# A change to a kernel

A Trainium2 kernel in raw Bass. Each change is traced through the code before it is run; then its result is given, and at the end why.

## The inputs

From the reference program:

~~~python
kernel_name = 'mk_macaron_d1_jaxref_r4_38c966'
~~~

The reference program's inputs, by name, type and shape:

~~~text
L0_attn_x: float32 [4, 512, 512]
L0_attn_w_in: float32 [2560, 512]
L0_attn_w_out: float32 [512, 512]
L0_ffn_switch_w: float32 [8, 262144]
L0_ffn_switch_b: float32 [8]
L0_ffn_w1: float32 [8, 32, 32]
L0_ffn_b1: float32 [8, 32]
L0_ffn_w2: float32 [8, 32, 32]
L0_ffn_b2: float32 [8, 32]
L0_ffn_w3: float32 [512, 512]
L0_ffn_b3: float32 [512]
~~~

## The kernel

This version passes the check below. Parts that the changes do not touch are left out, as marked.

~~~python
from contextlib import ExitStack
import concourse.bass as bass
from concourse import mybir
P = 128
ALU = mybir.AluOpType
ACT = mybir.ActivationFunctionType
AX = mybir.AxisListType
F32 = mybir.dt.float32
F32R = mybir.dt.float32r
BF16 = mybir.dt.bfloat16
B, S, D = 4, 512, 512
NT = S // P
KC = D // P
E, TOPK = 8, 2
HD = 32
HPC = P // HD
CHUNK = 64
ROLES = 5
GUARD = 1e-6
LN_EPS = 1e-5
RMS_EPS = 1.1920928955078125e-07
A_MIN, A_MAX = 0.6, 0.9995
TAKEN = -3e38
FB = HD + 1
JOB_Q, JOB_A, JOB_K, JOB_V, JOB_G = range(ROLES)
IN_JOBS = ROLES * KC
H_JOBS = TOPK * KC
class Steps:
    def __init__(self, eng, sem):
        self.eng, self.sem, self.base, self.n = eng, sem, 0, 0
    def mark(self, ins):
        self.n += 1
        ins.then_inc(self.sem, 1)
        return self.base + self.n
    def wait(self, value):
        self.eng.wait_ge(self.sem, value)
    def do(self, ins):
        self.wait(self.mark(ins))
def macaron_kernel(nc, x, w_in, w_out, switch_w, switch_b, w1, b1, w2, b2, w3, b3, out):
    x2_dram = nc.dram_tensor("x2_dram", (B, S, D), F32).ap()
    with ExitStack() as ctx:
        def sb(name, shape, dt=F32, into=ctx):
            return into.enter_context(nc.sbuf_tensor(name, shape, dt))
        def sem(name):
            return ctx.enter_context(nc.semaphore(name))
# ... lines 46 to 66 left out
        x1 = sb("x1", [P, NT, D])
# ... lines 68 to 73 left out
            xl = sb("xl", [P, KC, S], F32R, into=region)
# ... lines 75 to 107 left out
        x1p = sb("x1p", [P, NT, D])
# ... lines 109 to 119 left out
        stats = sb("stats", [P, NT, 6])
# ... lines 121 to 124 left out
        neg_half = sb("neg_half", [P, NT * HPC])
# ... lines 126 to 137 left out
        fence = sb("fence", [P, 1])
# ... lines 139 to 147 left out
        def is_late(f):
            return isinstance(f, int) and f >= B
        def ffn_set(f):
            return (late1 if f % 2 else late0) if is_late(f) else ffn0
        def xt_slot(f, c):
            return c if is_late(f) else c % 2
        def ffn_input(f):
            if isinstance(f, int) and f > B:
                return ((xa1, s_xa1, 16), (x1p, s_xa2, 16), (xa, s_xa, 16 * (B + 2)))[f - B - 1]
            return xa, s_xa, 16 * (f + 1)
        def hid_set(f, c):
            return hid1 if is_late(f) and c % 2 else hid0
        banks = [ctx.enter_context(nc.psum_tensor(f"bank{i}", [P, 512], F32)) for i in range(8)]
        in_bank = banks[0:4]
        t_bank = banks[4:6]
        o_bank = banks[6:8]
        s_small = sem("s_small")
        s_xr = [sem(f"s_xr{i}") for i in range(2)]
        SW_PARTS = [1, 1, 4, 4]
# ... lines 167 to 193 left out
        s_h = sem("s_h")
        s_gelu = sem("s_gelu")
        s_hh = sem("s_hh")
        s_hl = sem("s_hl")
        s_ob = sem("s_ob")
        s_obf = sem("s_obf")
        s_zh = sem("s_zh")
        s_zl = sem("s_zl")
# ... lines 202 to 204 left out
        s_t2 = sem("s_t2")
        s_t2a = sem("s_t2a")
        s_t2v = sem("s_t2v")
        s_in = sem("s_in")
        s_ina = sem("s_ina")
# ... lines 210 to 225 left out
        FIRST = ["O0", "O1", "O2", "O3", "W0", "W1", "W2", "W3"]
        ROW = ["A0", "A1", "O0", "O1", "O2", "A2", "O3", "W0", "W1", "W2", "W3", "A3"]
        row_base = len(FIRST)
        last_base = row_base + (B - 1) * len(ROW)
        late_base = last_base + NT
        def job_first(name):
            return FIRST.index(name)
        def job_row(b, name):
            return b * len(ROW) + (row_base + ROW.index(name))
        def job_last(name):
            return last_base + int(name[1])
        def job_late(f, name):
            n, r = int(name[1]), f - B
            if name[0] == "O":
                return late_base + (n if r == 0 else KC + 8 * (r - 1) + 2 * n + 1)
            return late_base + KC + (8 * r + 2 * n if r < B - 1 else 8 * (B - 1) + n)
        EVENTS = [(0, t, 0, B) for t in range(NT)]
        EVENTS += [(1, 0, 0, B - 1), (1, 1, 0, B - 1), (1, 0, B - 1, B), (1, 1, B - 1, B),
                   (1, 2, 0, B - 1), (1, 2, B - 1, B), (1, 3, 0, B - 1), (1, 3, B - 1, B)]
        def event(phase, t, whole):
            return 1 + max(n for n, (p, u, lo, hi) in enumerate(EVENTS) if (p, u) == (phase, t)
                           and (whole or lo == 0))
        def mm3(pe, res, a_hi, a_lo, b_hi, b_lo, start, stop):
            pe.matmul(res, a_hi, b_hi, start=start, stop=False)
            pe.matmul(res, a_hi, b_lo, start=False, stop=False)
            return pe.matmul(res, a_lo, b_hi, start=False, stop=stop)
        block = ctx.enter_context(nc.Block())
        @block.sync
        def _(sp):
            def row_of(src, f):
                return src[f].rearrange("(t p) d -> p t d", p=P)
            def chunk_load(src, t, rows):
                dst = xa if t % 2 == 0 else x1p
                sp.dma_start(dst[:, 0:rows], src[0:rows, t * P:(t + 1) * P, :].rearrange("b p d -> p b d")
                             ).then_inc(s_xr[t % 2], 16)
            def weight_load(t):
                n = E * D // SW_PARTS[t]
                src = switch_w[:, t].rearrange("p d e c -> p (d e c)")
                dst = route_w[:, t].rearrange("p d e c -> p (d e c)")
                for i in range(SW_PARTS[t]):
                    sp.dma_start(dst[:, i * n:(i + 1) * n], src[:, i * n:(i + 1) * n]).then_inc(s_sw[t][i], 16)
            def table_loads():
                for n, (w, bias) in enumerate(((w1, b1), (w2, b2))):
                    sp.dma_start(tab[n][:, 0:HD, :], w.partition_broadcast(HPC)).then_inc(s_small, 16)
                    sp.dma_start(tab[n][:, HD, :], bias.partition_broadcast(HPC)).then_inc(s_small, 16)
                sp.dma_start(b3_half[:], b3.partition_broadcast(P)).then_inc(s_small, 16)
                sp.dma_start(sw_bias[:], switch_b.partition_broadcast(P)).then_inc(s_small, 16)
# ... lines 273 to 290 left out
            def store_x2(b, t, src, job):
                sp.wait_ge(s_obf, job + 1)
                sp.dma_start(x2_dram[b, t * P:(t + 1) * P, :], src[:, t, :]).then_inc(s_x2, 16)
            with sp.Fori(0, B - 1) as b:
                sp.wait_ge(s_obf, b * len(ROW) + row_base)
                sp.dma_start(xa[:], row_of(x, b + 1)).then_inc(s_xa, 16)
                for t in range(NT):
                    store_x2(b, t, x1p, job_row(b, f"A{t}"))
            sp.wait_ge(s_x2, 16 * NT * (B - 1))
            sp.wait_ge(s_obf, last_base)
            chunk_load(x2_dram, 0, B - 1)
            chunk_load(x2_dram, 1, B - 1)
# ... lines 303 to 311 left out
            for t in range(NT):
                store_x2(B - 1, t, x1, job_last(f"A{t}"))
            sp.wait_ge(s_rn, event(1, 2, False))
            sp.dma_start(xa[:], row_of(x2_dram, 0)).then_inc(s_xa, 16)
            sp.wait_ge(s_rm, 2 * NT)
            sp.dma_start(xa1[:], row_of(x2_dram, 1)).then_inc(s_xa1, 16)
            sp.dma_start(x1p[:], row_of(x2_dram, 2)).then_inc(s_xa2, 16)
            for f in range(B, 2 * B):
                for t in range(NT):
                    sp.wait_ge(s_obf, job_late(f, f"W{t}") + 1)
                    sp.dma_start(out[f - B, t * P:(t + 1) * P, :], x1[:, t, :]).then_inc(s_out[t], 16)
                if f == B:
                    sp.wait_ge(s_x2, 16 * NT * B)
# ... lines 325 to 328 left out
        def _(pe):
            def route(phase):
                if phase == 1:
                    pe.wait_ge(s_obf, late_base - 1)
                for t in range(NT):
                    pe.wait_ge(s_rn, event(phase, t, True))
                    xn = xnw if t % 2 == 0 else xnr
                    for d in range(D // HD):
                        if d % (D // HD // SW_PARTS[t]) == 0:
                            pe.wait_ge(s_sw[t][d // (D // HD // SW_PARTS[t])], 16 * (phase + 1))
                        mm = pe.matmul(o_bank[0][:, 0:E * HD], xn[:, d * P:(d + 1) * P],
                                       route_w[:, t, d],
                                       start=(t == 0 and d == 0), stop=(t == NT - 1 and d == D // HD - 1))
                    mm.then_inc(s_rm, 1)
            def logits(phase):
                if phase == 1:
                    pe.wait_ge(s_obf, late_base)
                pe.wait_ge(s_mix, phase + 1)
                pe.matmul(o_bank[1][:, 0:B * E], ones[:], lmix[:].rearrange("p b e -> p (b e)"),
                          start=True, stop=True).then_inc(s_lg, 1)
            def t1(f, c, after_row, after_ffn):
                if c == 0:
                    pe.wait_ge(s_xn, NT * (f + 1))
                if c >= 2:
                    pe.wait_ge(s_t1e, KC * f + c - 1)
                elif after_row is not None:
                    pe.wait_ge(s_mse if c == 0 else s_qn, KC * (after_row + 1))
                elif after_ffn:
                    pe.wait_ge(s_t1e, KC * f - 1 + c)
                for t in range(NT):
                    tp = pe.transpose(t_bank[c % 2][:, t * P:(t + 1) * P],
                                      xnw[:, t * D + c * P:t * D + (c + 1) * P], ident[:])
                tp.then_inc(s_t1, 1)
            def hidden(f, c, after_row, after_ffn):
                use = ffn_set(f)
                if c == 0:
                    pe.wait_ge(s_sel[0], f + 1)
                pe.wait_ge(s_t1e, KC * f + c + 1)
                pe.wait_ge(s_xtl, KC * f + c + 1)
                for k in range(TOPK):
                    j = TOPK * c + k
                    if j >= 4:
                        pe.wait_ge(s_gelu, H_JOBS * f + j - 3)
                    elif after_row is not None:
                        pe.wait_ge(s_ina, IN_JOBS * after_row + 17 + j)
                        if j == 2:
                            pe.wait_ge(s_u, KC * (after_row + 1))
                    elif after_ffn:
                        pe.wait_ge(s_gelu, H_JOBS * f - 3 + j)
                    mm3(pe, in_bank[j % 4][:], use["w_hi"][0][:, k, :], use["w_lo"][0][:, k, :],
                        use["xt_hi"][:, xt_slot(f, c), :], use["xt_lo"][:, xt_slot(f, c), :], True, True).then_inc(s_h, 1)
            def bank_free(job, first=False):
                if not first:
                    pe.wait_ge(s_obf, job - 1)
            def experts_out(f, c, job, first=False):
                use = ffn_set(f)
                if c == 0:
                    pe.wait_ge(s_sel[1], f + 1)
                bank_free(job, first)
                _, hi, lo = hid_set(f, c)
                bank = o_bank[job_bank(job)]
                for k in range(TOPK):
                    pe.wait_ge(s_hl, H_JOBS * f + TOPK * c + k + 1)
                    mm = mm3(pe, bank[:], use["w_hi"][1][:, k, :], use["w_lo"][1][:, k, :], hi[:, k, :],
                             lo[:, k, :], k == 0, k == TOPK - 1)
                mm.then_inc(s_ob, 1)
            def project(t, job, a_hi, a_lo, w_hi, w_lo, chunks=range(KC), chunk_wait=lambda k: None):
                if chunks[0] == 0:
                    bank_free(job)
                tok = slice(t * P, (t + 1) * P)
                bank = o_bank[job_bank(job)]
                for k in chunks:
                    chunk_wait(k)
                    mm = mm3(pe, bank[:], a_hi[:, k, tok], a_lo[:, k, tok], w_hi[:, k, :], w_lo[:, k, :],
                             k == 0, k == KC - 1)
                if chunks[-1] == KC - 1:
                    mm.then_inc(s_ob, 1)
            def w3_tile(f, t, job):
                use = ffn_set(f)
                def z_ready(k):
                    if t == 0:
                        pe.wait_ge(s_zh, KC * f + k + 1)
                        pe.wait_ge(s_zl, KC * f + k + 1)
                project(t, job, use["z_hi"], use["z_lo"], w3_hi, w3_lo, chunk_wait=z_ready)
            def out_tile(b, t, job, chunks=range(KC)):
                if t == 0:
                    pe.wait_ge(s_yh, KC * b + chunks[-1] + 1)
                    pe.wait_ge(s_yl, KC * b + chunks[-1] + 1)
                project(t, job, y_hi, y_lo, wo_hi, wo_lo, chunks)
            def t2(b, t):
                pe.wait_ge(s_xn1, NT * b + t + 1)
                if t >= 2:
                    pe.wait_ge(s_t2a, NT * b + t - 1)
                    pe.wait_ge(s_t2v, NT * b + t - 1)
                for c in range(KC):
                    tp = pe.transpose(t_bank[t % 2][:, c * P:(c + 1) * P],
                                      xnw[:, t * D + c * P:t * D + (c + 1) * P], ident[:])
                tp.then_inc(s_t2, 1)
            def in_part(b, first):
                pe.wait_ge(s_t2a, NT * (b + 1))
                pe.wait_ge(s_t2v, NT * (b + 1))
                for c in range(KC):
                    if first:
                        pe.wait_ge(s_whi, 3 + c)
                        if c < 3:
                            pe.wait_ge(s_wlo, 1 + c)
                        else:
                            pe.wait_ge(s_wlp, 3)
                    for r in range(ROLES):
                        j = ROLES * c + r
                        bank = in_bank[j % 4]
                        if j < 4:
                            pe.wait_ge(s_gelu, H_JOBS * b + 5 + j)
                        else:
                            pe.wait_ge(s_ina, IN_JOBS * b + j - 3)
                            if (j - 4) % ROLES == JOB_V:
                                pe.wait_ge(s_u, KC * b + (j - 4) // ROLES + 1)
                        for k in range(KC):
                            pe.matmul(bank[:], win_hi[:, c, r, k, :], xh[:, k, :], start=(k == 0), stop=False)
                            pe.matmul(bank[:], win_hi[:, c, r, k, :], xl[:, k, :], start=False, stop=False)
                        for k in range(KC):
                            mm = pe.matmul(bank[:], win_lo[:, c, r, k, :], xbf[:, k, :], start=False,
                                           stop=(k == KC - 1))
                        mm.then_inc(s_in, 1)
                        if r == JOB_A:
                            pe.wait_ge(s_sq, KC * b + c + 1)
                            if c >= 1:
                                pe.wait_ge(s_mse, KC * b + c)
                            for t in range(NT):
                                mm = pe.matmul(t_bank[0][:, t * HPC:(t + 1) * HPC], q_sq[:, t * P:(t + 1) * P],
                                               head_of[:], start=True, stop=True)
                            mm.then_inc(s_ms, 1)
                        if r == (JOB_V if c == KC - 1 else JOB_G):
                            pe.wait_ge(s_rsw, KC * b + c + 1)
                            if c >= 1:
                                pe.wait_ge(s_qn, KC * b + c)
                            for t in range(NT):
                                mm = pe.transpose(t_bank[1][:, t * P:(t + 1) * P],
                                                  rs_wide[:, t].rearrange("p j c -> p (j c)"), ident[:])
                            mm.then_inc(s_rst, 1)
            def job_bank(job):
                return job_parity[0]
            job_parity = [0]
            def run(parity, fn, *args, **part):
                job_parity[0] = parity % 2
                fn(*args, **part)
            def row_end(b):
                f = b + 1
                def do(name, **part):
                    job, parity = job_row(b, name), row_base + ROW.index(name)
                    n = int(name[1])
                    if name[0] == "O":
                        run(parity, experts_out, f, n, job)
                    elif name[0] == "W":
                        run(parity, w3_tile, f, n, job)
                    else:
                        run(parity, out_tile, b, n, job, **part)
                for c in range(KC):
                    t1(f, c, b, False)
                    if c in (1, 2):
                        do(f"A{c - 1}", chunks=range(KC - 1))
                hidden(f, 0, b, False)
                hidden(f, 1, b, False)
                for name in ("A0", "A1"):
                    do(name, chunks=range(KC - 1, KC))
                do("O0")
                hidden(f, 2, b, False)
                do("O1")
                hidden(f, 3, b, False)
                for name in ROW[ROW.index("O2"):]:
                    if name == "W3":
                        t2(f, 0)
                    if name == "A3":
                        t2(f, 1)
                        t2(f, 2)
                    do(name)
                t2(f, 3)
            pe.wait_ge(s_pc, 1)
            route(0)
            for c in range(KC):
                t1(0, c, None, False)
            logits(0)
            hidden(0, 0, None, False)
            hidden(0, 1, None, False)
            for c in range(KC):
                run(c, experts_out, 0, c, job_first(f"O{c}"), c < 2)
                if c < 2:
                    hidden(0, c + 2, None, False)
            pe.wait_ge(s_whi, 1)
            pe.wait_ge(s_wlp, 1)
            for t in range(NT):
                if t == 3:
                    t2(0, 0)
                run(t, w3_tile, 0, t, job_first(f"W{t}"))
            for t in range(1, NT):
                t2(0, t)
            in_part(0, True)
            row_end(0)
            with pe.Fori(1, B - 1) as b:
                in_part(b, False)
                row_end(b)
            in_part(B - 1, False)
            for chunks in (range(KC - 1), range(KC - 1, KC)):
                for t in range(2):
                    run(last_base + t, out_tile, B - 1, t, job_last(f"A{t}"), chunks)
            for t in range(2, NT):
                run(last_base + t, out_tile, B - 1, t, job_last(f"A{t}"))
            route(1)
            for c in range(KC):
                t1(B, c, B - 1, False)
            logits(1)
            hidden(B, 0, B - 1, False)
            hidden(B, 1, B - 1, False)
            for f in range(B, 2 * B):
                for c in range(KC):
                    if f > B:
                        job = job_late(f - 1, f"W{c}")
                        run(job, w3_tile, f - 1, c, job)
                    run(job_late(f, f"O{c}"), experts_out, f, c, job_late(f, f"O{c}"))
                    if c < 2:
                        hidden(f, c + 2, B - 1, f > B)
                    if f + 1 < 2 * B:
                        if c in (1, 2):
                            t1(f + 1, 2 * c - 2, None, True)
                            t1(f + 1, 2 * c - 1, None, True)
                        if c == 3:
                            hidden(f + 1, 0, None, True)
                            hidden(f + 1, 1, None, True)
            for t in range(NT):
                job = job_late(2 * B - 1, f"W{t}")
                run(job, w3_tile, 2 * B - 1, t, job)
        @block.scalar
        def _(act):
            def route_exp(phase):
                act.wait_ge(s_sh, phase + 1)
                act.activation(probs[:], lg[:], ACT.Exp).then_inc(s_exp, 1)
            def t1_out(f, c):
                use = ffn_set(f)
                act.wait_ge(s_t1, KC * f + c + 1)
                if is_late(f) and f > B + 1:
                    if c == 0:
                        act.wait_ge(s_zl, KC * (f - 1))
                        act.wait_ge(s_h, H_JOBS * (f - 1))
                elif c == 0 and not (isinstance(f, int) and f in (0, B + 1)):
                    act.wait_ge(s_zl, KC * f)
                act.activation(use["xt"][:, c, :], t_bank[c % 2][:], ACT.Copy)
                act.activation(use["xt_hi"][:, xt_slot(f, c), :], t_bank[c % 2][:], ACT.Copy).then_inc(s_t1e, 1)
            def gelu(f, c):
                for k in range(TOPK):
                    act.wait_ge(s_h, H_JOBS * f + TOPK * c + k + 1)
                    if is_late(f) or not (isinstance(f, int) and f == 0 and c == 0):
                        bufs = 2 if is_late(f) else 1
                        act.wait_ge(s_hl, H_JOBS * f + TOPK * (c - bufs) + k + 1)
                    act.activation(hid_set(f, c)[0][:, k, :], in_bank[(TOPK * c + k) % 4][:], ACT.Gelu,
                                   bias=ffn_set(f)["sel"][0][:, k, HD:FB]).then_inc(s_gelu, 1)
            def hidden_hi(f, c, read_job):
                src, hi, _ = hid_set(f, c)
                if read_job is not None:
                    act.wait_ge(s_ob, read_job + 1)
                for k in range(TOPK):
                    act.wait_ge(s_gelu, H_JOBS * f + TOPK * c + k + 1)
                    act.activation(hi[:, k, :], src[:, k, :], ACT.Copy).then_inc(s_hh, 1)
            def z_out(f, c, job):
                act.wait_ge(s_obf, job + 1)
                if is_late(f) and f >= B + 2 and c == 0:
                    act.wait_ge(s_ob, job_late(f - 2, "W3") + 1)
                use = ffn_set(f)
                act.activation(use["z_hi"][:, c, :], use["xt"][:, c, :], ACT.Copy).then_inc(s_zh, 1)
            def ffn(f, job, begun=lambda: None, between=lambda: None):
                t1_out(f, 0)
                t1_out(f, 1)
                begun()
                gelu(f, 0)
                t1_out(f, 2)
                gelu(f, 1)
                t1_out(f, 3)
                between()
                gelu(f, 2)
                z_out(f, 0, job("O0"))
                gelu(f, 3)
                for c in range(1, KC):
                    z_out(f, c, job(f"O{c}"))
            def t2_out(b):
                for t in range(NT):
                    act.wait_ge(s_t2, NT * b + t + 1)
                    src = t_bank[t % 2][:].rearrange("p (c s) -> p c s", c=KC)
                    cols = slice(t * P, (t + 1) * P)
                    act.activation(xh[:, :, cols], src, ACT.Copy)
                    act.activation(xbf[:, :, cols], src, ACT.Copy).then_inc(s_t2a, 1)
            def y_out(b, c):
                act.wait_ge(s_y, KC * b + c + 1)
                act.activation(y_hi[:, c, :], yt[:], ACT.Copy).then_inc(s_yh, 1)
            def group(b, c):
                def bank(r):
                    act.wait_ge(s_in, IN_JOBS * b + ROLES * c + r + 1)
                    return in_bank[(ROLES * c + r) % 4][:]
                src = bank(JOB_Q)
                if c >= 1:
                    act.wait_ge(s_ms, KC * b + c)
                act.activation(q_sq[:], src, ACT.Square).then_inc(s_sq, 1)
                if c >= 1:
                    act.wait_ge(s_qm, KC * b + c)
                act.activation(qt[:], src, ACT.Copy).then_inc(s_ina, 1)
                src = bank(JOB_A)
                act.activation(decay[:], src, ACT.Sigmoid, bias=two[:]).then_inc(s_ina, 1)
                act.wait_ge(s_ms, KC * b + c + 1)
                if c >= 1:
                    act.wait_ge(s_rs, KC * b + c)
                act.activation(ms[:], t_bank[0][:, 0:NT * HPC], ACT.Identity, scale=1.0 / HD,
                               bias=rms_eps[:]).then_inc(s_mse, 1)
                src = bank(JOB_K)
                act.activation(kt[:], src, ACT.Tanh).then_inc(s_ina, 1)
                src = bank(JOB_V)
                if c >= 1:
                    act.wait_ge(s_y, KC * b + c)
                    y_out(b, c - 1)
                act.activation(vt[:], src, ACT.Copy).then_inc(s_ina, 1)
                src = bank(JOB_G)
                act.activation(gt[:], src, ACT.Sigmoid).then_inc(s_ina, 1)
            def attention(b):
                for c in range(KC):
                    group(b, c)
            def split_hi(i, dst, src):
                act.wait_ge(s_raw[i], 16)
                act.activation(dst, src, ACT.Copy).then_inc(s_whi, 1)
            def split_in(g):
                split_hi(2 + g, win_hi[:, g].rearrange("p r k n -> p (r k n)"), raw[:, (g + 2) % 3, :])
            def begun():
                w3_raw = raw[:, 0, 0:KC * D]
                act.wait_ge(s_raw[0], 16)
                act.activation(w3_raw, w3_raw, ACT.Copy, scale=0.5).then_inc(s_w3h, 1)
                route_exp(0)
                act.wait_ge(s_w3h, 1)
                split_hi(0, w3_hi[:].rearrange("p k n -> p (k n)"), w3_raw)
                split_hi(1, wo_hi[:].rearrange("p k n -> p (k n)"), raw[:, 1, 0:KC * D])
            act.wait_ge(s_small, 16 * 6)
            act.activation(b3_half[:], b3_half[:], ACT.Copy, scale=0.5).then_inc(s_b3, 1)
            act.wait_ge(s_pc, 1)
            ffn(0, job_first, begun, lambda: split_in(0))
            split_in(1)
            split_in(2)
            t2_out(0)
            split_in(3)
            act.wait_ge(s_wlo, 3)
            act.wait_ge(s_wlp, 3)
            with act.Fori(0, B - 1) as b:
                attention(b)
                ffn(b + 1, lambda name: job_row(b, name), lambda: y_out(b, KC - 1))
                t2_out(b + 1)
            attention(B - 1)
            y_out(B - 1, KC - 1)
            for c in range(KC):
                t1_out(B, c)
            route_exp(1)
            for c in range(2):
                gelu(B, c)
                hidden_hi(B, c, None)
            for f in range(B, 2 * B):
                for c in range(KC):
                    z_out(f, c, job_late(f, f"O{c}"))
                    if f + 1 < 2 * B:
                        if c in (1, 2):
                            t1_out(f + 1, 2 * c - 2)
                            t1_out(f + 1, 2 * c - 1)
# ... lines 693 to 700 left out
        def _(pool):
            own = Steps(pool, s_po)
            for ap, value in ((ident, 0.0), (diag, 0.0), (head_of, 1.0), (neg_half, -0.5), (two, 2.0), (ones, 1.0),
                              (rms_eps, RMS_EPS)):
                own.mark(pool.memset(ap[:], value))
            for e in range(E):
                own.mark(pool.memset(rank[:, e:e + 1], float(E - e)))
            own.wait(own.n)
            own.mark(pool.affine_select(out=ident[:], in_=ident[:], compare_op=ALU.not_equal, fill=1.0, base=0,
                                        pattern=[[-1, P]], channel_multiplier=1))
            for j in range(HPC):
# ... lines 712 to 717 left out
            def route_rstd(n):
                _, t, lo, hi = EVENTS[n]
                pool.wait_ge(s_rv, n + 1)
                pool.tensor_tensor(rstd[:, lo:hi, t], mv[:, lo:hi, t, 1], neg_half[:, 0:hi - lo],
                                   ALU.pow).then_inc(s_rp, 1)
            def xt_split(f, c):
                pool.wait_ge(s_t1e, KC * f + c + 1)
                if c >= 2 and not is_late(f):
                    pool.wait_ge(s_h, H_JOBS * f + TOPK * (c - 1))
                use, slot = ffn_set(f), xt_slot(f, c)
                pool.tensor_tensor(use["xt_lo"][:, slot, :], use["xt"][:, c, :], use["xt_hi"][:, slot, :],
                                   ALU.subtract).then_inc(s_xtl, 1)
            def z_split(f, c):
                use = ffn_set(f)
                pool.wait_ge(s_zh, KC * f + c + 1)
                pool.tensor_tensor(use["z_lo"][:, c, :], use["xt"][:, c, :], use["z_hi"][:, c, :],
                                   ALU.subtract).then_inc(s_zl, 1)
            def residual_bias(f, t):
                ap = ffn_input(f)[0][:, t, :]
                pool.wait_ge(s_xn, NT * f + t + 1)
                pool.tensor_tensor(ap, ap, b3_half[:], ALU.add).then_inc(s_xb, 1)
            def ffn(f):
                for c in range(KC):
                    xt_split(f, c)
                for c in range(KC):
                    z_split(f, c)
            def ln_rstd(b):
                for t in range(NT):
                    pool.wait_ge(s_v1, NT * b + t + 1)
                    pool.tensor_tensor(rstd1[:, t:t + 1], mv1[:, t, 1:2], neg_half[:, 0:1],
                                       ALU.pow).then_inc(s_p1, 1)
            def group(b, c):
                pool.wait_ge(s_mse, KC * b + c + 1)
                if c >= 1:
                    pool.wait_ge(s_rsw, KC * b + c)
                pool.tensor_tensor(rs[:], ms[:], neg_half[:], ALU.pow).then_inc(s_rs, 1)
                pool.wait_ge(s_rs, KC * b + c + 1)
                if c >= 1:
                    pool.wait_ge(s_rst, KC * b + c)
                pool.tensor_tensor(rs_wide[:].rearrange("p t j c -> p (t j) c"),
                                   rs[:].unsqueeze(2).to_broadcast([P, NT * HPC, HD]),
                                   ones[:, 0:1].unsqueeze(2).to_broadcast([P, NT * HPC, HD]),
                                   ALU.mult).then_inc(s_rsw, 1)
                pool.wait_ge(s_ina, IN_JOBS * b + ROLES * c + JOB_G + 1)
                pool.tensor_tensor(gv[:], gt[:], vt[:], ALU.mult).then_inc(s_gv, 1)
                pool.wait_ge(s_gv, KC * b + c + 1)
                pool.tensor_tensor(vt[:], vt[:], gv[:], ALU.subtract).then_inc(s_w, 1)
            def split_lo(i, dst, src, hi):
                pool.wait_ge(s_whi, i + 1)
                pool.tensor_tensor(dst, src, hi, ALU.subtract).then_inc(s_wlp, 1)
# ... lines 768 to 809 left out
        def _(ve):
            own = Steps(ve, s_ve)
            def route_event(n):
                phase, t, lo, hi = EVENTS[n]
                slot = xa if t % 2 == 0 else x1p
                xn = xnw if t % 2 == 0 else xnr
                if lo == 0:
                    ve.wait_ge(s_xr[t % 2], 16 * (2 * phase + t // 2 + 1))
                def src(b):
                    return x1[:, t, :] if lo > 0 else slot[:, b, :]
                for b in range(lo, hi):
                    m = own.mark(ve.bn_stats(stats[:, b, :], src(b)))
                own.wait(m)
                for b in range(lo, hi):
                    m = own.mark(ve.bn_aggr(mv[:, b, t, :], stats[:, b, :]))
                own.wait(m)
                ve.tensor_scalar(mv[:, lo:hi, t, 1], mv[:, lo:hi, t, 1], LN_EPS, None, ALU.add).then_inc(s_rv, 1)
                ve.wait_ge(s_rp, n + 1)
# ... lines 828 to 834 left out
            def choose(phase):
                def over_e(ap):
                    return ap.unsqueeze(2).to_broadcast([P, B, E])
# ... lines 838 to 848 left out
                for k, of in enumerate((lg, lg2)):
                    own.do(ve.tensor_reduce(red[:], of[:], AX.X, ALU.max))
                    ins = ve.tensor_tensor(of[:], of[:], over_e(red[:]), ALU.subtract)
                    if k == 0:
                        ins.then_inc(s_sh, 1)
                        ve.wait_ge(s_sh, phase + 1)
                    else:
                        own.do(ins)
                    own.do(ve.scalar_tensor_tensor(out=eq[:], in0=of[:], scalar=0.0, in1=rank_b,
# ... lines 858 to 863 left out
            def gate(phase):
                ve.wait_ge(s_exp, phase + 1)
                own.do(ve.tensor_reduce(red[:], probs[:], AX.X, ALU.add))
                own.do(ve.reciprocal(red[:], red[:]))
                own.do(ve.tensor_tensor(probs[:], probs[:], red[:].unsqueeze(2).to_broadcast([P, B, E]), ALU.mult))
                for k in range(TOPK):
                    m = own.mark(ve.tensor_tensor(pick_g[:, :, k, :], pick[:, :, k, :], probs[:], ALU.mult))
                own.wait(m)
            def select(row, f, n):
                use = ffn_set(f)
                prod, w_diag, choice = use["prod"], use["w_diag"], (pick, pick_g)[n]
                sel, hi, lo = use["sel"][n], use["w_hi"][n], use["w_lo"][n]
                for k in range(TOPK):
                    m = own.mark(ve.tensor_tensor(
                        prod[:, k], tab[n][:],
                        choice[:, bass.ds(row, 1), k, :].to_broadcast([P, FB, E]), ALU.mult))
                own.wait(m)
                own.do(ve.tensor_reduce(sel[:], prod[:], AX.X, ALU.add))
                for k in range(TOPK):
                    m = own.mark(ve.tensor_tensor(
                        w_diag[:, k], sel[:, k, 0:HD].unsqueeze(1).to_broadcast([P, HPC, HD]),
                        head_of[:].unsqueeze(2).to_broadcast([P, HPC, HD]), ALU.mult))
                if n == 1:
                    m = own.mark(ve.tensor_tensor(use["b2"][:], sel[:, 0, HD:FB], sel[:, 1, HD:FB], ALU.add))
                own.wait(m)
                own.do(ve.tensor_copy(hi[:].rearrange("p k (j c) -> p k j c", j=HPC), w_diag[:]))
                ve.tensor_tensor(lo[:].rearrange("p k (j c) -> p k j c", j=HPC), w_diag[:],
# ... lines 891 to 893 left out
            def normalise(f, row):
                src, *loaded = ffn_input(f)
                ve.wait_ge(*loaded)
                for t in range(NT):
                    ve.tensor_scalar(xnw[:, t * D:(t + 1) * D], src[:, t, :], mv[:, bass.ds(row, 1), t, 0],
                                     rstd[:, bass.ds(row, 1), t], ALU.subtract, ALU.mult).then_inc(s_xn, 1)
            def split_hidden(f, c, read_job):
                src, hi, lo = hid_set(f, c)
                for k in range(TOPK):
                    ve.wait_ge(s_gelu, H_JOBS * f + TOPK * c + k + 1)
                    if k == 0 and read_job is not None:
                        ve.wait_ge(s_ob, read_job + 1)
                    own.do(ve.tensor_copy(hi[:, k, :], src[:, k, :]))
                    ve.tensor_tensor(lo[:, k, :], src[:, k, :], hi[:, k, :], ALU.subtract).then_inc(s_hl, 1)
            def hidden_lo(f, c):
                src, hi, lo = hid_set(f, c)
                for k in range(TOPK):
                    ve.wait_ge(s_hh, H_JOBS * (f - B) + TOPK * c + k + 1)
                    ve.tensor_tensor(lo[:, k, :], src[:, k, :], hi[:, k, :], ALU.subtract).then_inc(s_hl, 1)
            def add_experts(f, c, job, parity):
                ve.wait_ge(s_ob, job + 1)
                use = ffn_set(f)
                ve.scalar_tensor_tensor(out=use["xt"][:, c, :], in0=o_bank[parity % 2][:], scalar=use["b2"][:],
                                        in1=use["xt"][:, c, :], op0=ALU.add, op1=ALU.add).then_inc(s_obf, 1)
            def w3_add(f, t, job, parity):
                ve.wait_ge(s_xb, NT * f + t + 1)
                ve.wait_ge(s_ob, job + 1)
                ve.tensor_tensor(x1[:, t, :], o_bank[parity % 2][:], ffn_input(f)[0][:, t, :],
                                 ALU.add).then_inc(s_obf, 1)
            def norm1(f, t):
                ve.wait_ge(s_p1, NT * f + t + 1)
                ve.tensor_scalar(xnw[:, t * D:(t + 1) * D], x1[:, t, :], mv1[:, t, 0:1], rstd1[:, t:t + 1],
                                 ALU.subtract, ALU.mult).then_inc(s_xn1, 1)
            def w3_norm(f, t, job, parity):
                if t >= 1:
                    norm1(f, t - 1)
                w3_add(f, t, job, parity)
                ve.wait_ge(s_obf, job + 1)
                own.do(ve.bn_stats(stats[:, t, :], x1[:, t, :]))
                ve.tensor_copy(fence[:], neg_half[:, 0:1])
                own.do(ve.bn_aggr(mv1[:, t, :], stats[:, t, :]))
                ve.tensor_scalar(mv1[:, t, 1:2], mv1[:, t, 1:2], LN_EPS, None, ALU.add).then_inc(s_v1, 1)
                if t == NT - 1:
                    norm1(f, t)
            def out_add(t, job, parity, src, dst):
                ve.wait_ge(s_ob, job + 1)
                ve.tensor_tensor(dst[:, t, :], src[:, t, :], o_bank[parity % 2][:], ALU.add).then_inc(s_obf, 1)
            def t2_lo(b, t):
                ve.wait_ge(s_t2a, NT * b + t + 1)
                cols = slice(t * P, (t + 1) * P)
                ve.tensor_tensor(xl[:, :, cols], t_bank[t % 2][:].rearrange("p (c s) -> p c s", c=KC),
                                 xh[:, :, cols], ALU.subtract).then_inc(s_t2v, 1)
            def group(b, c):
                job = IN_JOBS * b + ROLES * c
                ve.wait_ge(s_ina, job + JOB_A + 1)
                own.do(ve.tensor_scalar(decay[:], decay[:], A_MIN, A_MAX, ALU.max, ALU.min))
                first = decay[:].rearrange("p (n s) -> p n s", s=CHUNK)[:, :, 0:1]
                own.do(ve.tensor_scalar(starts[:].rearrange("p (n s) -> p n s", s=CHUNK)[:, :, 0:1], first,
                                        1.0 / GUARD, None, ALU.mult))
                pref_done = own.mark(ve.tensor_tensor_scan(pref[:], decay[:], starts[:], 0.0, ALU.mult, ALU.max))
                ve.wait_ge(s_ina, job + JOB_V + 1)
                ve.tensor_tensor(kt[:], kt[:], in_bank[(ROLES * c + JOB_V) % 4][:], ALU.mult).then_inc(s_u, 1)
                ve.wait_ge(s_u, KC * b + c + 1)
                own.wait(pref_done)
                in_done = own.mark(ve.scalar_tensor_tensor(out=pref[:], in0=pref[:], scalar=1.0, in1=kt[:],
                                                           op0=ALU.min, op1=ALU.mult))
                ve.wait_ge(s_rst, KC * b + c + 1)
                ve.tensor_tensor(qt[:], qt[:], t_bank[1][:], ALU.mult).then_inc(s_qn, 1)
                own.wait(in_done)
                own.do(ve.tensor_tensor_scan(kt[:], decay[:], pref[:], 0.0, ALU.mult, ALU.add))
                ve.wait_ge(s_qn, KC * b + c + 1)
                ve.tensor_tensor(yt[:], qt[:], kt[:], ALU.mult).then_inc(s_qm, 1)
                ve.wait_ge(s_qm, KC * b + c + 1)
                ve.wait_ge(s_ina, job + JOB_G + 1)
                own.do(ve.tensor_tensor(yt[:], yt[:], gt[:], ALU.mult))
                ve.wait_ge(s_w, KC * b + c + 1)
                ve.tensor_tensor(yt[:], yt[:], vt[:], ALU.add).then_inc(s_y, 1)
            def y_low(b, c):
                ve.wait_ge(s_yh, KC * b + c + 1)
                ve.tensor_tensor(y_lo[:, c, :], yt[:], y_hi[:, c, :], ALU.subtract).then_inc(s_yl, 1)
            def split_in(g):
                ve.wait_ge(s_whi, 3 + g)
                ve.tensor_tensor(win_lo[:, g].rearrange("p r k n -> p (r k n)"), raw[:, (g + 2) % 3, :],
                                 win_hi[:, g].rearrange("p r k n -> p (r k n)"), ALU.subtract).then_inc(s_wlo, 1)
            def attention(b, before):
                for c in range(KC):
                    group(b, c)
                    before(c)
                    y_low(b, c)
            ve.wait_ge(s_pc, 1)
            for n in range(NT):
                route_event(n)
            ve.wait_ge(s_rm, NT - 1)
            normalise(0, 0)
            ve.wait_ge(s_small, 16 * 6)
            choose(0)
            select(0, 0, 0)
            gate(0)
            select(0, 0, 1)
            split_hidden(0, 0, None)
            for c in range(KC):
                if c < KC - 1:
                    split_hidden(0, c + 1, job_first(f"O{c}"))
                add_experts(0, c, job_first(f"O{c}"), c)
                if c == 1:
                    split_in(0)
            split_in(1)
            for t in range(NT):
                if t == 2:
                    own.do(ve.memset(starts[:], 0.0))
                w3_norm(0, t, job_first(f"W{t}"), t)
                if t >= 2:
                    t2_lo(0, t - 2)
            t2_lo(0, 2)
            t2_lo(0, 3)
            split_in(2)
            base = own.base + own.n
            with ve.Fori(0, B - 1) as b:
                own.base, own.n = base + b * VE_ROW_STEPS, 0
                def before(c):
                    if c == 0:
                        select(b + 1, b + 1, 0)
                        select(b + 1, b + 1, 1)
                    if c == 1:
                        normalise(b + 1, b + 1)
                attention(b, before)
                split_hidden(b + 1, 0, None)
                for name in ROW:
                    job, parity, n = job_row(b, name), row_base + ROW.index(name), int(name[1])
                    if name[0] == "O":
                        if n < KC - 1:
                            split_hidden(b + 1, n + 1, job)
                        add_experts(b + 1, n, job, parity)
                    elif name[0] == "W":
                        if n == NT - 1:
                            t2_lo(b + 1, 0)
                            own.do(ve.tensor_copy(x1p[:, n, :], x1[:, n, :]))
                        w3_norm(b + 1, n, job, parity)
                    elif n < NT - 1:
                        out_add(n, job, parity, x1, x1p)
                    else:
                        for t in range(1, NT):
                            t2_lo(b + 1, t)
                        out_add(n, job, parity, x1p, x1p)
                assert own.n == VE_ROW_STEPS, own.n
            own.base, own.n = base + (B - 1) * VE_ROW_STEPS, 0
            def early(c):
                if c in (1, 2):
                    route_event(NT + c - 1)
            attention(B - 1, early)
            for t in range(NT):
                out_add(t, job_last(f"A{t}"), last_base + t, x1, x1)
                if t < 2:
                    ve.wait_ge(s_obf, job_last(f"A{t}") + 1)
                    route_event(NT + 2 + t)
            ve.wait_ge(s_obf, late_base)
            for n in range(NT + 4, len(EVENTS)):
                route_event(n)
            ve.wait_ge(s_rm, 2 * NT - 1)
            normalise(B, 0)
            choose(1)
            select(0, B, 0)
            gate(1)
            select(0, B, 1)
# ... lines 1058 to 1060 left out
            for f in range(B, 2 * B):
                for c in range(KC):
                    if f > B:
# ... lines 1064 to 1066 left out
                        elif c == 0:
                            ve.wait_ge(s_x2, 16 * NT * B)
                        w3_add(f - 1, c, job, job)
                    add_experts(f, c, job_late(f, f"O{c}"), job_late(f, f"O{c}"))
                    if f + 1 < 2 * B:
# ... lines 1072 to 1081 left out
            for t in range(NT):
                job = job_late(2 * B - 1, f"W{t}")
                ve.wait_ge(s_out[t], 16 * (B - 1))
                w3_add(2 * B - 1, t, job, job)
VE_ROW_STEPS = 54
def kernel(**inputs):
# ... lines 1088 to 1107 left out
    for name, arr in arrays.items():
        arr = np.ascontiguousarray(arr)
        feed[f"in_{name}"] = arr
        args.append(nc.dram_tensor(f"in_{name}", arr.shape, mybir.dt.from_np(arr.dtype), kind="ExternalInput").ap())
    args.append(nc.dram_tensor("out_0", (B, S, D), F32, kind="ExternalOutput").ap())
# ... lines 1113 to 1116 left out
~~~

## The check

Each version is built for the chip and then run in the instruction-level simulator with its race detector on. The run must end, and the outputs must be finite and agree with the reference within bounds. A version can fail by a data race, a semaphore race, a deadlock, NaN or inf, wrong values, a read of memory that it has not written, or a refusal by the build. The simulator fills memory that was never written with NaN and refuses most reads of bytes that still belong to an earlier tile.

## Change 1, to the kernel above

~~~diff
--- before.py
+++ after.py
@@ -416,12 +416,11 @@
                     pe.wait_ge(s_yl, KC * b + chunks[-1] + 1)
                 project(t, job, y_hi, y_lo, wo_hi, wo_lo, chunks)
             def t2(b, t):
+                if t == 0:
+                    pe.wait_ge(s_gelu, H_JOBS * (b + 1))
                 pe.wait_ge(s_xn1, NT * b + t + 1)
-                if t >= 2:
-                    pe.wait_ge(s_t2a, NT * b + t - 1)
-                    pe.wait_ge(s_t2v, NT * b + t - 1)
                 for c in range(KC):
-                    tp = pe.transpose(t_bank[t % 2][:, c * P:(c + 1) * P],
+                    tp = pe.transpose(in_bank[t][:, c * P:(c + 1) * P],
                                       xnw[:, t * D + c * P:t * D + (c + 1) * P], ident[:])
                 tp.then_inc(s_t2, 1)
             def in_part(b, first):
@@ -437,9 +436,7 @@
                     for r in range(ROLES):
                         j = ROLES * c + r
                         bank = in_bank[j % 4]
-                        if j < 4:
-                            pe.wait_ge(s_gelu, H_JOBS * b + 5 + j)
-                        else:
+                        if j >= 4:
                             pe.wait_ge(s_ina, IN_JOBS * b + j - 3)
                             if (j - 4) % ROLES == JOB_V:
                                 pe.wait_ge(s_u, KC * b + (j - 4) // ROLES + 1)
@@ -507,7 +504,8 @@
             route(0)
             for c in range(KC):
                 t1(0, c, None, False)
-            logits(0)
+                if c == 1:
+                    logits(0)
             hidden(0, 0, None, False)
             hidden(0, 1, None, False)
             for c in range(KC):
@@ -536,7 +534,8 @@
             route(1)
             for c in range(KC):
                 t1(B, c, B - 1, False)
-            logits(1)
+                if c == 1:
+                    logits(1)
             hidden(B, 0, B - 1, False)
             hidden(B, 1, B - 1, False)
             for f in range(B, 2 * B):
@@ -611,7 +610,7 @@
             def t2_out(b):
                 for t in range(NT):
                     act.wait_ge(s_t2, NT * b + t + 1)
-                    src = t_bank[t % 2][:].rearrange("p (c s) -> p c s", c=KC)
+                    src = in_bank[t][:].rearrange("p (c s) -> p c s", c=KC)
                     cols = slice(t * P, (t + 1) * P)
                     act.activation(xh[:, :, cols], src, ACT.Copy)
                     act.activation(xbf[:, :, cols], src, ACT.Copy).then_inc(s_t2a, 1)
@@ -665,10 +664,9 @@
             act.activation(b3_half[:], b3_half[:], ACT.Copy, scale=0.5).then_inc(s_b3, 1)
             act.wait_ge(s_pc, 1)
             ffn(0, job_first, begun, lambda: split_in(0))
-            split_in(1)
-            split_in(2)
+            for g in range(1, KC):
+                split_in(g)
             t2_out(0)
-            split_in(3)
             act.wait_ge(s_wlo, 3)
             act.wait_ge(s_wlp, 3)
             with act.Fori(0, B - 1) as b:
@@ -925,23 +923,28 @@
                 ve.tensor_scalar(xnw[:, t * D:(t + 1) * D], x1[:, t, :], mv1[:, t, 0:1], rstd1[:, t:t + 1],
                                  ALU.subtract, ALU.mult).then_inc(s_xn1, 1)
             def w3_norm(f, t, job, parity):
+                w3_add(f, t, job, parity)
+                ve.wait_ge(s_obf, job + 1)
+                m = own.mark(ve.bn_stats(stats[:, t, :], x1[:, t, :]))
+                own.wait(m)
                 if t >= 1:
                     norm1(f, t - 1)
-                w3_add(f, t, job, parity)
-                ve.wait_ge(s_obf, job + 1)
-                own.do(ve.bn_stats(stats[:, t, :], x1[:, t, :]))
-                ve.tensor_copy(fence[:], neg_half[:, 0:1])
+                else:
+                    ve.tensor_copy(fence[:], neg_half[:, 0:1])
                 own.do(ve.bn_aggr(mv1[:, t, :], stats[:, t, :]))
                 ve.tensor_scalar(mv1[:, t, 1:2], mv1[:, t, 1:2], LN_EPS, None, ALU.add).then_inc(s_v1, 1)
                 if t == NT - 1:
+                    t2_lo(f, 0)
                     norm1(f, t)
+                    for u in range(1, NT):
+                        t2_lo(f, u)
             def out_add(t, job, parity, src, dst):
                 ve.wait_ge(s_ob, job + 1)
                 ve.tensor_tensor(dst[:, t, :], src[:, t, :], o_bank[parity % 2][:], ALU.add).then_inc(s_obf, 1)
             def t2_lo(b, t):
                 ve.wait_ge(s_t2a, NT * b + t + 1)
                 cols = slice(t * P, (t + 1) * P)
-                ve.tensor_tensor(xl[:, :, cols], t_bank[t % 2][:].rearrange("p (c s) -> p c s", c=KC),
+                ve.tensor_tensor(xl[:, :, cols], in_bank[t][:].rearrange("p (c s) -> p c s", c=KC),
                                  xh[:, :, cols], ALU.subtract).then_inc(s_t2v, 1)
             def group(b, c):
                 job = IN_JOBS * b + ROLES * c
@@ -995,17 +998,10 @@
                 if c < KC - 1:
                     split_hidden(0, c + 1, job_first(f"O{c}"))
                 add_experts(0, c, job_first(f"O{c}"), c)
-                if c == 1:
-                    split_in(0)
+            split_in(0)
+            for t in range(NT):
+                w3_norm(0, t, job_first(f"W{t}"), t)
             split_in(1)
-            for t in range(NT):
-                if t == 2:
-                    own.do(ve.memset(starts[:], 0.0))
-                w3_norm(0, t, job_first(f"W{t}"), t)
-                if t >= 2:
-                    t2_lo(0, t - 2)
-            t2_lo(0, 2)
-            t2_lo(0, 3)
             split_in(2)
             base = own.base + own.n
             with ve.Fori(0, B - 1) as b:
@@ -1024,16 +1020,13 @@
                         if n < KC - 1:
                             split_hidden(b + 1, n + 1, job)
                         add_experts(b + 1, n, job, parity)
+                        if n == 1:
+                            own.do(ve.tensor_copy(x1p[:, NT - 1, :], x1[:, NT - 1, :]))
                     elif name[0] == "W":
-                        if n == NT - 1:
-                            t2_lo(b + 1, 0)
-                            own.do(ve.tensor_copy(x1p[:, n, :], x1[:, n, :]))
                         w3_norm(b + 1, n, job, parity)
                     elif n < NT - 1:
                         out_add(n, job, parity, x1, x1p)
                     else:
-                        for t in range(1, NT):
-                            t2_lo(b + 1, t)
                         out_add(n, job, parity, x1p, x1p)
                 assert own.n == VE_ROW_STEPS, own.n
             own.base, own.n = base + (B - 1) * VE_ROW_STEPS, 0
~~~

### Trace

1. Hunks in order.
- `t2`: at `t == 0` adds `pe.wait_ge(s_gelu, H_JOBS * (b + 1))`, drops the `s_t2a`/`s_t2v` waits for `t >= 2`, writes `in_bank[t]` instead of `t_bank[t % 2]`.
- `in_part`: drops the `s_gelu` wait for `j < 4`.
- PE main: `logits(0)` and `logits(1)` move after `t1(.., 1, ..)`.
- `t2_out` reads `in_bank[t]`.
- ACT main: `split_in(3)` moves before `t2_out(0)`.
- `w3_norm`: `w3_add` first, `norm1(f, t - 1)` after `bn_stats`, all four `t2_lo` at `t == 3`.
- `t2_lo` reads `in_bank[t]`.
- VE prologue: `split_in(0)` and `split_in(1)` move, `own.do(ve.memset(starts[:], 0.0))` is removed.
- VE loop: the copy `x1[:, 3]` to `x1p[:, 3]` moves from "W3" to after "O1"; the `t2_lo` calls go.

2. Can `t2` overwrite an `in_bank` that is still read? `H_JOBS` is 8. `t2(0, 0)` waits for `s_gelu >= 8`, `t2(1, 0)` for 16, `t2(3, 0)` for 32. These values count all eight gelus of ffn f, which are the last readers of banks 0 to 3. Attention reads of the row before come earlier on ACT. VE's read of the JOB_V bank at c = 3 (j = 18, bank 2) is covered by `pe.wait_ge(s_u, ...)` in `hidden` at j = 2. On PE `t2(f, 0)` is issued before tiles 1 to 3, so one wait serves all four.

3. Do the dropped `t2` waits matter? Each tile now has its own bank, so nothing is reused inside a row. ACT and VE do not share a bank at once, because `t2_lo` holds `ve.wait_ge(s_t2a, NT * b + t + 1)`.

4. `in_part` without the `s_gelu` wait: it opens with `s_t2a >= NT * (b + 1)` and `s_t2v >= NT * (b + 1)`, which are 4 for b = 0 and 16 for b = 3. All readers of the transposed banks are then finished, and the gelus precede those transposes by step 2. The first matmul has `start=(k == 0)`, so the bank bits are reset.

5. `logits` moved. PE order: `t1(0,0)`, `t1(0,1)`, `logits(0)`, `t1(0,2)`. It waits on `s_mix`, raised by VE in `choose` after `normalise(0, 0)`. The increment of `s_mix` is among the lines left out. `t1(0,2)` waits for `s_t1e >= 1`, given by `t1_out(0, 0)`. In phase 1 ACT runs four `t1_out(B, c)` and then `route_exp(1)`; `t1(B,2)` follows `logits(1)`, which needs only VE and `s_obf >= late_base`. No printed line forms a cycle.

6. Deadlock in the prologue from the new VE order? At t = 3 VE runs `w3_add(0,3)` (needs W3 from PE), `norm1(0,2)`, `t2_lo(0,0)`, `norm1(0,3)`. PE issues `t2(0,0)` before W3 and needs `s_xn1 >= 1`, which `norm1(0,0)` gives inside `w3_norm(0,1)` after `w3_add(0,1)`; W1 is issued earlier. `t2_lo(0,0)` needs ACT's `t2_out(0)`, now behind `split_in(1..3)`.

7. `split_in(3)` on ACT waits for `s_raw[5]` and reads `raw[:, 2]`, the slot `split_in(0)` also uses (g = 0 gives 2, g = 3 gives 5 % 3 = 2). That load can only follow VE's `split_in(0)`, which now sits before the `w3_norm` loop and needs `s_whi >= 3` from ACT's `between()`. `split_in(1)` reads slot 0 and `split_in(2)` slot 1, held before by w3 and wo. The loads and their waits are left out; the printed lines give no cycle, since VE's `split_in(0)` precedes the first `t2_lo`.

8. Loop order, row b, f = b + 1. PE: `t2(f,0)`, W3, `t2(f,1)`, `t2(f,2)`, A3, `t2(f,3)`. VE: `w3_add(f,3)`, `norm1(f,2)`, `t2_lo(f,0)`, `norm1(f,3)`, `t2_lo(f,1..3)`, then `out_add` for A3. `t2_lo(f,3)` needs `t2(f,3)`, issued after A3 on PE. A3 waits in `bank_free` for `s_obf >= job - 1`. For b = 0 the job is 8 + 11 = 19, so the wait is 18, reached by `w3_add` of W2 (job 17). A3 runs without `out_add`, and `t2(f,3)` gets `s_xn1` from `norm1(f,3)`. The chain ends.

9. Moved copy to `x1p[:, 3]`. It reads `x1[:, 3]`, written by the previous `w3_add` and next overwritten at W3 of this row; `own.do` waits for it. The previous row's `store_x2(b - 1, 3, x1p, ..)` reads `x1p[:, 3]` by DMA. No printed wait on `s_x2` orders the copy after that store, and the `xa` load is issued before the stores, so `s_xa` does not cover it. A race is possible from b = 1; lines left out could bear on it, so it stays open.

10. Step count. `w3_norm` still marks `bn_stats` and `bn_aggr`, two per call. The copy is still one mark per row. `VE_ROW_STEPS = 54` holds. The prologue loses one mark, and `base` is computed from `own.n`.

11. Who writes `starts` before its first read? In `group(0, 0)`, `ve.tensor_scalar(starts[:].rearrange("p (n s) -> p n s", s=CHUNK)[:, :, 0:1], ...)` writes one column per chunk: 0, 64, ..., 448, which is 8 of 512. Then `ve.tensor_tensor_scan(pref[:], decay[:], starts[:], 0.0, ALU.mult, ALU.max)` reads all 512. The removed memset supplied the other 504 columns. The Pool memset list covers `ident`, `diag`, `head_of`, `neg_half`, `two`, `ones`, `rms_eps` and `rank`, not `starts`. The diff adds no other write. So the scan reads 504 columns per partition that nothing printed has written under that name. The allocation of `starts` is left out; the memset's late place at `t == 2` fits bytes shared with an earlier tensor, in which case the read meets an earlier tile's bytes and is refused.

12. If the bytes are fresh instead, they hold NaN. The Trainium skill does not say what max does with NaN. The read itself is of unwritten memory either way.

13. Weighing. The read in step 11 happens on every schedule, in `group(0, 0)` at the first loop trip, b = 0. The possible race of step 9 cannot occur before b = 1. Steps 2 to 8 and 10 close on printed lines, apart from unseen loads. The forecast is a failure at the scan's read of `starts`, as memory never written or still another tile's, with NaN as the second possibility.

Verdict before the run: it reads memory that it has not written, or goes out of bounds (chance of passing: 4 in 100).

### Result

The version read memory that it had not written, or went out of bounds.

~~~text
RuntimeError: Attempt to read data for sbuf tensor starts (id: 19) accessed memory that's potentially conflicting with
  - route_w (line 43, 
~~~

## Trying a fix

Step 11 found this fault. The message names its tensor, `starts` (id 19), and confirms the shared bytes: they still belong to `route_w`, named with line 43. The deleted memset must return after `route(0)`; its old place at `t == 2` keeps the passing version's order.

~~~diff
--- before.py
+++ after.py
@@ -1001,4 +1001,6 @@
             split_in(0)
             for t in range(NT):
+                if t == 2:
+                    own.do(ve.memset(starts[:], 0.0))
                 w3_norm(0, t, job_first(f"W{t}"), t)
             split_in(1)
~~~

The memset gives all 512 columns a writer before the scan, after `s_ob` for W1 has shown `route(0)` finished. Its mark enters `base`, so `VE_ROW_STEPS` stays 54. The remaining risk is a race the first fault hid, chiefly the moved `x1p` copy. `normalise` has by then waited for an `xa` load queued behind the earlier stores, and ring order puts their reads first. A pass is likely. Chance of passing: 82 in 100.

The patched version passed the check.

The run confirms that the restored memset ends the refused read, and it reports no race at the moved `x1p` copy; the patched version was not run on a chip. The patch cures the fault: all 512 columns have a writer before the scan. It gives up only the removal of the memset and its wait. The place after the `w3_norm` loop, before `base` is computed, would also do. No hunk was tested alone.

## Why change 1 failed

Every column that a scan reads from a tensor must first be written under that tensor's name, whether its bytes are fresh or shared with an earlier tensor. As the check states, the simulator fills fresh bytes with NaN and refuses most reads of bytes that still belong to an earlier tile. Before the change the memset at `t == 2` did that for `starts`, and its zeros let `ALU.max` keep the running product between chunk starts.

On a chip (not run) the scan would take leftover bytes. Because of `op0=ALU.min` with `scalar=1.0`, a finite leftover changes the clamped `pref` only where the true `pref` is below 1 and the leftover raises it, so harm depends on the data.

The trace in hindsight. Step 11 decided it; its 8 and 504 recount. Its guess of shared bytes rested on the left-out allocation, and the message bears it out, which leaves the fresh bytes of step 12 aside.

Step 9 errs in "the `xa` load is issued before the stores, so `s_xa` does not cover it". That order holds inside one SP trip, but the store in question belongs to trip b - 1. In trip b, `normalise` waits for `16 * (b + 2)`, the load of that same trip, issued after `store_x2(b - 1, 3, ..)`. The Trainium skill, "DMA: Bandwidth & Descriptors", says that a later descriptor's completion on one queue of an engine implies that earlier ones finished reading. The copy after "O1" follows that `normalise`, so this likely orders it. The patched version keeps the copy, and no race was reported.

Steps 5 and 7 rested partly on left-out lines; the patched version ended with those orders.

To carry over. When a change deletes or moves a write, such as a memset, find every read of that buffer that it supplied and count the columns the remaining writes cover; a strided write of 8 columns does not initialise a scan operand of 512.
